# A change to a kernel

A Trainium2 kernel in raw Bass. Each change is traced through the code before it is run; then its result is given, and at the end why.

## The inputs

The reference program's inputs, by name, type and shape:

~~~text
x: float32 [64, 256, 256]
ctx_1024: float32 [64, 77, 256]
L0_xattn_wq: float32 [256, 1024]
L0_xattn_wk: float32 [256, 1024]
L0_xattn_wv: float32 [256, 1024]
L0_xattn_wo: float32 [1024, 256]
L0_xattn_norm_w: float32 [256]
L1_xattn_mq_w: float32 [16, 256, 16]
L1_xattn_mq_b: float32 [16, 16]
L1_xattn_mk_w: float32 [16, 256, 16]
L1_xattn_mk_b: float32 [16, 16]
L1_xattn_mv_w: float32 [16, 256, 16]
L1_xattn_mv_b: float32 [16, 16]
L1_xattn_m_proj_w: float32 [256, 256]
L1_xattn_m_proj_b: float32 [256]
L1_xattn_cq_w: float32 [16, 256, 16]
L1_xattn_cq_b: float32 [16, 16]
L1_xattn_ck_w: float32 [16, 256, 16]
L1_xattn_ck_b: float32 [16, 16]
L1_xattn_cv_w: float32 [16, 256, 16]
L1_xattn_cv_b: float32 [16, 16]
L1_xattn_c_proj_w: float32 [256, 256]
L1_xattn_c_proj_b: float32 [256]
L1_xattn_f_w1: float32 [256, 1024]
L1_xattn_f_b1: float32 [1024]
L1_xattn_f_w2: float32 [1024, 256]
L1_xattn_f_b2: float32 [256]
L1_xattn_ln1_g: float32 [256]
L1_xattn_ln1_b: float32 [256]
L1_xattn_ln2_g: float32 [256]
L1_xattn_ln2_b: float32 [256]
L1_xattn_ln3_g: float32 [256]
L1_xattn_ln3_b: float32 [256]
~~~

## The kernel

This version passes the check below. Parts that the changes do not touch are left out, as marked.

~~~python
from contextlib import ExitStack
import concourse.bass as bass
from concourse import mybir
ALU = mybir.AluOpType
ACT = mybir.ActivationFunctionType
AX_X = mybir.AxisListType.X
AX_XY = mybir.AxisListType.XY
F32 = mybir.dt.float32
F32R = mybir.dt.float32r
BF16 = mybir.dt.bfloat16
P = 128
EPS_RMS = 1e-6
EPS_LN = 1e-5
MASKED = -1e30
RINGS = {"bank": 8, "split": 1, "chain": 1, "max": 1, "summed": 1}
FIRST = 24
USES = {
    "stat": {"chain": 2}, "rms": {"chain": 3}, "norm": {}, "turn": {"bank": 1, "split": 1},
    "q0": {"bank": 1}, "k0": {"bank": 1}, "v0": {"bank": 1}, "ctx": {"bank": 1, "split": 1},
    "qs0": {"bank": 1, "max": 1, "summed": 1, "chain": 1}, "ln": {"chain": 2}, "mt": {"bank": 1},
    "tr0": {"bank": 1}, "pv0": {"bank": 1, "split": 1}, "wo": {"bank": 1},
    "ck": {"bank": 1}, "cv": {"bank": 1}, "q1": {"bank": 1}, "k1": {"bank": 1}, "v1": {"bank": 1},
    "qsA": {"bank": 4, "max": 4}, "qsB": {"bank": 4, "max": 4}, "qs2": {"bank": 4, "max": 4},
    "skA": {"bank": 4}, "skB": {"bank": 4}, "sk2": {"bank": 4},
    "pv": {"bank": 1, "split": 1}, "proj": {"bank": 1},
    "h": {"bank": 1, "chain": 1}, "f2": {"bank": 1},
}
LOOP_ORDER_TEXT = """
rms+ pv.1.1:6 v0.0-:2 proj.1.0:6 stat.2.0 tr0.1.1-:3 qs0.1.3-:7 tr0.0.0-:4 norm.2.0 qs0.0.2-:6 proj.1.1:5
v0.1-:4 pv0.1-:3 tr0.1.0-:2 qs0.1.2-:1 stat.2.1 norm.2.1 turn.2.0:6 turn.2.1:5 tr0.1.3-:0 pv0.0-:2 q1.2:5
norm.0+ turn.0+:3 tr0.0.2-:4 tr0.1.2-:0 tr0.0.3-:6 qs2.1:2541 pv0.3-:0 pv0.2-:3 q0.2+:7 qs2.0:6230 wo.0-:4
stat.1.0- norm.1.0- wo.1-:5 stat.1.1- q0.1+:4 ln.2 q0.0+:3 norm.1.1- mt.2:5 turn.1.0-:2 turn.1.1-:6
sk2.0:5170 sk2.1:6432 k1-:5 q1.1-:1 pv.2.0:2 pv.2.1:7 ck-:3 qsB.1-:6501 cv-:2 proj.2.1:3 proj.2.0:6 stat.3.0
ctx+:2 qsB.0-:0347 v1-:1 norm.3.0 k0.0+:5 turn.3.0:6 stat.3.1 k0.1+:2 norm.3.1 turn.3.1:1 qsA-:5437 ln.1-
h.0:6 h.1:2 q0.3+:0 qs0.0.1+:1 qs0.1.1+:3 h.3:2 h.2:4 mt.1-:6 tr0.0.1+:5 skA.0-:7601 qs0.0.0+:5 skB-:2734
f2.0:0 qs0.1.0+:4 qs0.0.3+:6 pv.1.0-:5 skA.1-:7231 f2.1:0
"""
ACT_ORDER_TEXT = """
pv.1.1 v0.0 tr0.1.1 tr0.0.0 qs0.1.3 qs0.0.2 v0.1 pv0.1 tr0.1.0 turn.2.0 turn.2.1 tr0.1.3 qs0.1.2 pv0.0 q1.2
turn.0 tr0.0.2 tr0.1.2 tr0.0.3 qs2.1/0 pv0.3 pv0.2 qs2.1/2 qs2.1/3 qs2.1/1 q0.2 qs2.0/0 qs2.0/3 qs2.0/2
qs2.0/1 ln.2 q0.1 q0.0 mt.2 turn.1.0 turn.1.1 sk2.0/0 sk2.0/3 sk2.0/1 sk2.0/2 sk2.1/0 sk2.1/3 sk2.1/2 sk2.1/1
k1 pv.2.0 q1.1 pv.2.1 ck qsB.1/0 cv qsB.1/2 qsB.1/3 ctx qsB.1/1 qsB.0/0 qsB.0/2 qsB.0/3 v1 k0.0 qsB.0/1
turn.3.0 k0.1 turn.3.1 qsA/0 qsA/1 qsA/2 qsA/3 ln.1 qs0.0.1 qs0.1.1 q0.3 mt.1 tr0.0.1 skA.0/0 skA.0/3 skA.0/2
skA.0/1 qs0.0.0 skB/0 skB/3 skB/2 skB/1 qs0.1.0 qs0.0.3 pv.1.0 skA.1/3 skA.1/2 skA.1/1 skA.1/0
"""
DVE_ORDER_TEXT = """
rms pv.1.1 proj.1.0 stat.2.0 qs0.1.3/0 qs0.0.2/0 norm.2.0 proj.1.1 stat.2.1 qs0.1.3/1 qs0.0.2/1 norm.2.1
norm.0 qs0.1.2/0 turn.2.0 turn.2.1 pv0.1 qs0.1.2/1 pv0.0 turn.0 qs2.1/0 qs2.1/2 qs2.1/3 qs2.1/1 pv0.3 pv0.2
qs2.0/0 qs2.0/3 qs2.0/2 qs2.0/1 wo.0 stat.1.0 norm.1.0 wo.1 stat.1.1 ln.2 norm.1.1 turn.1.0 turn.1.1 pv.2.0
pv.2.1 qsB.1/0 qsB.1/1 qsB.1/2 qsB.1/3 proj.2.1 proj.2.0 stat.3.0 ctx qsB.0/0 qsB.0/2 qsB.0/3 norm.3.0
stat.3.1 qsB.0/1 norm.3.1 turn.3.0 turn.3.1 qsA/0 qsA/1 qsA/2 qsA/3 h.0/0 h.0/1 h.1/0 h.1/1 qs0.0.1/0
qs0.1.1/0 ln.1 h.3/0 qs0.0.1/1 h.2/0 h.2/1 h.3/1 qs0.1.1/1 qs0.0.0/0 qs0.0.0/1 f2.0 qs0.1.0/0 qs0.0.3/0
qs0.1.0/1 qs0.0.3/1 pv.1.0 f2.1
"""
HEAD_ORDER_TEXT = """
# ... lines 56 to 58 left out
tr0.1.3@0:3 pv0.2@0:5 pv0.3@0:0 k0.0@1:7 wo.0@0:4 stat.1.0@0 wo.1@0:3 q0.1@1:2 k0.1@1:5 stat.1.1@0 norm.1.0@0
turn.1.0@0:1 norm.1.1@0 turn.1.1@0:6 q0.3@1:0 k1@0:7 q1.1@0:4 v1@0:3 qsA@0:2165 qsB.1@0:0743 q0.0@1:2 q0.2@1:1
qs0.0.1@1:6 qs0.1.1@1:5 qsB.0@0:0743 qs0.0.0@1:2 qs0.1.0@1:1 tr0.0.1@1:4 qs0.0.3@1:0 ln.1@0 mt.1@0:3 skB@0:6723
skA.0@0:1406 pv.1.0@0:5 skA.1@0:7231
"""
HEAD_ACT_ORDER_TEXT = """
ctx@0 k0.1@0 turn.0@0 k0.0@0 q0.2@0 q0.1@0 q0.0@0 qs0.0.1@0 qs0.1.0@0 qs0.0.0@0 qs0.1.1@0 v0.0@0 q0.3@0 v0.1@0
tr0.0.0@0 qs0.0.2@0 qs0.1.2@0 qs0.1.3@0 qs0.0.3@0 tr0.0.1@0 tr0.1.0@0 tr0.1.1@0 ck@0 tr0.1.2@0 tr0.0.2@0 pv0.0@0
pv0.1@0 tr0.0.3@0 tr0.1.3@0 ctx@1 pv0.2@0 turn.0@1 pv0.3@0 cv@0 k0.0@1 q0.1@1 turn.1.0@0 turn.1.1@0 k0.1@1 q0.3@1
k1@0 q1.1@0 v1@0 qsA@0/0 qsA@0/1 qsA@0/2 qsA@0/3 qsB.1@0/0 qsB.1@0/1 qsB.1@0/2 qsB.1@0/3 q0.0@1 qs0.0.1@1 q0.2@1
qsB.0@0/2 qsB.0@0/0 qsB.0@0/3 qsB.0@0/1 ln.1@0 qs0.0.0@1 qs0.1.0@1 mt.1@0 qs0.0.3@1 tr0.0.1@1 qs0.1.1@1 skB@0/0
skB@0/1 skB@0/2 skB@0/3 skA.0@0/0 skA.0@0/1 skA.0@0/2 skA.0@0/3 pv.1.0@0 skA.1@0/0 skA.1@0/1 skA.1@0/2 skA.1@0/3
"""
HEAD_DVE_ORDER_TEXT = """
rms@0 ctx@0 norm.0@0 turn.0@0 rms@1 qs0.0.1@0/0 qs0.0.0@0/0 qs0.1.0@0/0 qs0.1.1@0/0 qs0.0.1@0/1 norm.0@1
qs0.1.0@0/1 qs0.0.0@0/1 qs0.1.1@0/1 qs0.0.2@0/0 qs0.1.2@0/0 qs0.0.2@0/1 qs0.1.3@0/0 qs0.1.2@0/1 qs0.0.3@0/0
qs0.1.3@0/1 qs0.0.3@0/1 pv0.0@0 pv0.1@0 ctx@1 pv0.2@0 turn.0@1 pv0.3@0 wo.0@0 stat.1.0@0 norm.1.0@0 wo.1@0
stat.1.1@0 norm.1.1@0 turn.1.0@0 turn.1.1@0 qsA@0/0 qsA@0/1 qsA@0/2 qsB.1@0/0 qsB.1@0/1 qsB.1@0/2 qsB.1@0/3
qsA@0/3 qs0.0.1@1/0 qs0.1.1@1/0 qsB.0@0/2 qsB.0@0/0 qsB.0@0/1 qsB.0@0/3 qs0.0.0@1/0 qs0.1.0@1/0 qs0.0.1@1/1
ln.1@0 qs0.0.3@1/0 qs0.0.0@1/1 qs0.1.0@1/1 qs0.0.3@1/1 qs0.1.1@1/1 pv.1.0@0
"""
TAIL_ORDER_TEXT = """
tr0.1.1@1:1 qs0.1.3@1:2 pv.1.1@0:3 v0.1@1:4 proj.1.1@0:5 proj.1.0@0:6 tr0.1.0@1:7 tr0.0.0@1:0 rms@2 qs0.0.2@1:1
qs0.1.2@1:2 v0.0@1:3 stat.2.0@0 norm.2.0@0 stat.2.1@0 turn.2.0@0:4 pv0.0@1:5 norm.2.1@0 turn.2.1@0:7 turn.0@2:6
pv0.1@1:0 tr0.0.3@1:3 tr0.1.3@1:4 tr0.0.2@1:5 q1.2@0:7 pv0.3@1:1 qs2.1@0:4253 tr0.1.2@1:0 q0.2@2:7 q0.3@2:6
q0.1@2:0 pv0.2@1:2 qs2.0@0:1357 q0.0@2:4 wo.0@1:2 stat.1.0@1 norm.1.0@1 wo.1@1:7 ln.2@0 mt.2@0:3 turn.1.0@1:5
sk2.0@0:2146 sk2.1@0:0735 stat.1.1@1 ck@1:4 norm.1.1@1 turn.1.1@1:6 pv.2.0@0:1 k1@1:7 q1.1@1:2 v1@1:6
qsB.0@1:4105 qsA@1:7263 pv.2.1@0:1 cv@1:5 ctx@2:0 proj.2.1@0:1 proj.2.0@0:6 v0.1@2:0 k0.0@2:4 stat.3.0@0
norm.3.0@0 stat.3.1@0 qsB.1@1:6513 norm.3.1@0 qs0.0.1@2:0 qs0.1.1@2:7 qs0.0.0@2:4 qs0.1.0@2:2 k0.1@2:1
turn.3.1@0:7 tr0.0.0@2:4 turn.3.0@0:7 v0.0@2:3 h.3@0:5 h.1@0:7 h.0@0:2 ln.1@1 mt.1@1:6 qs0.0.2@2:5 skB@1:3410
tr0.0.1@2:6 tr0.1.0@2:2 qs0.1.2@2:0 tr0.1.1@2:7 qs0.0.3@2:6 h.2@0:3 skA.0@1:5470 f2.0@0:1 pv.1.0@1:2 skA.1@1:3650
f2.1@0:7 pv.1.1@1:4 pv0.1@2:1 proj.1.0@1:2 tr0.0.3@2:5 proj.1.1@1:0 pv0.0@2:3 stat.2.0@1 tr0.1.2@2:6 norm.2.0@1
tr0.0.2@2:7 qs0.1.3@2:4 stat.2.1@1 turn.2.0@1:1 norm.2.1@1 pv0.2@2:2 turn.2.1@1:5 tr0.1.3@2:0 q1.2@1:6 pv0.3@2:7
qs2.0@1:3145 qs2.1@1:2065 wo.0@2:7 stat.1.0@2 norm.1.0@2 wo.1@2:1 turn.1.0@2:4 ln.2@1 mt.2@1:5 stat.1.1@2
sk2.1@1:6702 norm.1.1@2 turn.1.1@2:1 sk2.0@1:3457 v1@2:1 k1@2:6 pv.2.0@1:2 pv.2.1@1:0 cv@2:7 q1.1@2:3
proj.2.0@1:5 proj.2.1@1:1 qsB.1@2:4620 stat.3.0@1 qsA@2:7351 norm.3.0@1 ck@2:2 turn.3.0@1:6 stat.3.1@1 norm.3.1@1
qsB.0@2:7654 turn.3.1@1:1 h.0@1:0 h.1@1:1 h.3@1:4 h.2@1:5 ln.1@2 mt.1@2:7 skB@2:0631 skA.0@2:2745 f2.0@1:1
pv.1.0@2:3 skA.1@2:0625 f2.1@1:7 pv.1.1@2:4 proj.1.0@2:1 proj.1.1@2:3 stat.2.0@2 norm.2.0@2 stat.2.1@2
turn.2.0@2:6 norm.2.1@2 turn.2.1@2:0 q1.2@2:5 qs2.0@2:2741 qs2.1@2:3605 ln.2@2 mt.2@2:4 sk2.1@2:7125 sk2.0@2:3604
pv.2.0@2:2 pv.2.1@2:7 proj.2.0@2:1 proj.2.1@2:4 stat.3.0@2 norm.3.0@2 stat.3.1@2 turn.3.0@2:3 norm.3.1@2
turn.3.1@2:0 h.2@2:5 h.0@2:6 h.1@2:2 h.3@2:7 f2.0@2:1 f2.1@2:4
"""
TAIL_ACT_ORDER_TEXT = """
tr0.1.1@1 qs0.1.3@1 pv.1.1@0 v0.1@1 tr0.1.0@1 tr0.0.0@1 v0.0@1 turn.2.0@0 pv0.0@1 turn.2.1@0 qs0.0.2@1 qs0.1.2@1
tr0.1.3@1 tr0.0.2@1 tr0.0.3@1 pv0.1@1 q1.2@0 turn.0@2 pv0.3@1 tr0.1.2@1 qs2.1@0/1 qs2.1@0/3 qs2.1@0/2 q0.2@2
qs2.1@0/0 pv0.2@1 qs2.0@0/3 qs2.0@0/1 qs2.0@0/2 qs2.0@0/0 ln.2@0 q0.0@2 q0.3@2 q0.1@2 mt.2@0 turn.1.0@1 sk2.0@0/2
sk2.0@0/3 sk2.0@0/1 sk2.1@0/1 sk2.0@0/0 turn.1.1@1 ck@1 pv.2.0@0 sk2.1@0/0 sk2.1@0/3 k1@1 q1.1@1 v1@1 sk2.1@0/2
qsB.0@1/1 qsB.0@1/3 qsB.0@1/2 pv.2.1@0 qsA@1/2 ctx@2 qsB.0@1/0 cv@1 qsA@1/3 v0.1@2 qsA@1/0 k0.0@2 qsA@1/1
qsB.1@1/2 qs0.1.1@2 qs0.0.0@2 turn.3.1@0 qsB.1@1/3 qsB.1@1/1 turn.3.0@0 qs0.1.0@2 qs0.0.1@2 qsB.1@1/0 ln.1@1
v0.0@2 tr0.0.0@2 k0.1@2 mt.1@1 qs0.0.2@2 skB@1/3 tr0.0.1@2 skB@1/0 skB@1/1 qs0.1.2@2 tr0.1.1@2 skB@1/2 tr0.1.0@2
qs0.0.3@2 skA.0@1/0 skA.0@1/3 skA.0@1/2 skA.0@1/1 pv.1.0@1 skA.1@1/2 skA.1@1/3 skA.1@1/0 skA.1@1/1 pv.1.1@1
pv0.1@2 tr0.0.3@2 pv0.0@2 tr0.1.2@2 tr0.0.2@2 turn.2.0@1 qs0.1.3@2 turn.2.1@1 pv0.2@2 tr0.1.3@2 q1.2@1 pv0.3@2
qs2.0@1/3 qs2.0@1/1 qs2.0@1/2 qs2.1@1/3 qs2.1@1/2 qs2.1@1/1 qs2.1@1/0 qs2.0@1/0 ln.2@1 turn.1.0@2 mt.2@1
sk2.1@1/1 turn.1.1@2 sk2.1@1/0 sk2.1@1/3 sk2.1@1/2 sk2.0@1/3 sk2.0@1/0 sk2.0@1/2 v1@2 sk2.0@1/1 k1@2 pv.2.0@1
pv.2.1@1 cv@2 q1.1@2 qsB.1@2/2 qsB.1@2/1 qsA@2/0 turn.3.0@1 qsA@2/2 qsB.1@2/0 qsA@2/3 qsB.1@2/3 turn.3.1@1
qsB.0@2/3 qsB.0@2/2 qsB.0@2/0 qsB.0@2/1 qsA@2/1 ln.1@2 ck@2 mt.1@2 skB@2/3 skB@2/2 skB@2/0 skB@2/1 skA.0@2/0
skA.0@2/3 skA.0@2/1 skA.0@2/2 pv.1.0@2 skA.1@2/1 skA.1@2/0 skA.1@2/3 skA.1@2/2 pv.1.1@2 turn.2.0@2 turn.2.1@2
q1.2@2 qs2.0@2/2 qs2.0@2/1 qs2.0@2/3 qs2.0@2/0 qs2.1@2/3 qs2.1@2/0 qs2.1@2/1 qs2.1@2/2 ln.2@2 mt.2@2 sk2.1@2/2
sk2.1@2/0 sk2.1@2/1 sk2.0@2/3 sk2.0@2/0 sk2.0@2/2 sk2.1@2/3 sk2.0@2/1 pv.2.0@2 pv.2.1@2 turn.3.0@2 turn.3.1@2
"""
TAIL_DVE_ORDER_TEXT = """
qs0.1.3@1/0 qs0.1.3@1/1 pv.1.1@0 rms@2 proj.1.1@0 proj.1.0@0 stat.2.0@0 stat.2.1@0 norm.2.0@0 norm.0@2 norm.2.1@0
turn.2.0@0 qs0.0.2@1/0 pv0.0@1 turn.2.1@0 qs0.1.2@1/0 qs0.0.2@1/1 qs0.1.2@1/1 pv0.1@1 turn.0@2 qs2.1@0/0
qs2.1@0/1 qs2.1@0/2 qs2.1@0/3 pv0.3@1 qs2.0@0/3 pv0.2@1 qs2.0@0/1 qs2.0@0/2 qs2.0@0/0 wo.0@1 stat.1.0@1 ln.2@0
norm.1.0@1 wo.1@1 stat.1.1@1 turn.1.0@1 norm.1.1@1 turn.1.1@1 pv.2.0@0 qsB.0@1/1 qsB.0@1/3 qsB.0@1/2 qsA@1/1
qsA@1/0 qsA@1/2 pv.2.1@0 qsA@1/3 qsB.0@1/0 ctx@2 proj.2.0@0 stat.3.0@0 proj.2.1@0 stat.3.1@0 norm.3.0@0
norm.3.1@0 qsB.1@1/1 qsB.1@1/2 qs0.0.1@2/0 qs0.1.1@2/0 qsB.1@1/0 qs0.0.0@2/0 qs0.1.0@2/0 qs0.1.1@2/1 qsB.1@1/3
qs0.0.0@2/1 turn.3.1@0 turn.3.0@0 qs0.1.0@2/1 h.3@0/0 h.3@0/1 ln.1@1 qs0.0.1@2/1 h.0@0/0 qs0.0.2@2/0 h.0@0/1
h.1@0/0 h.1@0/1 qs0.0.2@2/1 qs0.1.2@2/0 qs0.0.3@2/0 qs0.1.2@2/1 h.2@0/0 h.2@0/1 qs0.0.3@2/1 f2.0@0 pv.1.0@1
f2.1@0 pv.1.1@1 pv0.1@2 proj.1.0@1 stat.2.0@1 proj.1.1@1 stat.2.1@1 norm.2.0@1 qs0.1.3@2/0 pv0.0@2 norm.2.1@1
turn.2.0@1 qs0.1.3@2/1 turn.2.1@1 pv0.2@2 qs2.0@1/3 qs2.0@1/1 qs2.0@1/2 qs2.0@1/0 pv0.3@2 qs2.1@1/0 qs2.1@1/3
qs2.1@1/2 qs2.1@1/1 wo.0@2 stat.1.0@2 norm.1.0@2 wo.1@2 stat.1.1@2 ln.2@1 turn.1.0@2 norm.1.1@2 turn.1.1@2
pv.2.0@1 pv.2.1@1 proj.2.0@1 proj.2.1@1 stat.3.0@1 qsB.1@2/2 qsB.1@2/1 qsA@2/0 qsB.1@2/0 norm.3.0@1 qsA@2/2
qsA@2/1 turn.3.0@1 stat.3.1@1 qsA@2/3 qsB.1@2/3 norm.3.1@1 qsB.0@2/1 qsB.0@2/3 turn.3.1@1 qsB.0@2/2 qsB.0@2/0
h.0@1/0 h.0@1/1 h.1@1/0 h.1@1/1 ln.1@2 h.2@1/0 h.3@1/0 h.3@1/1 h.2@1/1 f2.0@1 pv.1.0@2 f2.1@1 pv.1.1@2 proj.1.0@2
proj.1.1@2 stat.2.0@2 stat.2.1@2 norm.2.0@2 norm.2.1@2 turn.2.0@2 turn.2.1@2 qs2.0@2/2 qs2.1@2/3 qs2.0@2/1
qs2.1@2/0 qs2.0@2/0 qs2.0@2/3 qs2.1@2/1 qs2.1@2/2 ln.2@2 pv.2.0@2 pv.2.1@2 proj.2.0@2 stat.3.0@2 proj.2.1@2
stat.3.1@2 norm.3.0@2 norm.3.1@2 turn.3.0@2 turn.3.1@2 h.2@2/0 h.2@2/1 h.0@2/0 h.0@2/1 h.1@2/0 h.3@2/0 h.3@2/1
h.1@2/1 f2.0@2 f2.1@2
"""
def step_of(word):
    name, *numbers = word.split(".")
    return (name, *map(int, numbers))
def steps(text):
    order, stages, banks = [], {}, {}
    for word in text.split():
        word, _, taken = word.partition(":")
        step = step_of(word.rstrip("+-"))
        order.append(step)
        stages[step] = {"+": 2, "-": 0}.get(word[-1], 1)
        banks[step] = [int(c) for c in taken]
    return order, stages, banks
def parts_of(text):
    items = []
    for word in text.split():
        word, _, part = word.partition("/")
        items.append((step_of(word), int(part) if part.isdigit() else part))
    return items
LOOP_ORDER, STAGES, BANKS = steps(LOOP_ORDER_TEXT)
class Plan:
    def __init__(self, pe, act, dve, banks):
        self.pe, self.act, self.dve, self.banks = pe, act, dve, banks
        self.steps = list(dict.fromkeys([*pe, *((x[0], x[2]) for x in (*act, *dve))]))
def tagged(text):
    for word in text.split():
        word, _, taken = word.partition(":")
        word, _, part = word.partition("/")
        name, _, tag = word.partition("@")
        yield step_of(name), int(part) if part else "", int(tag), [int(c) for c in taken]
def plan_of(pe_text, act_text, dve_text):
    return Plan([(step, tag) for step, _, tag, _ in tagged(pe_text)], [x[:3] for x in tagged(act_text)],
                [x[:3] for x in tagged(dve_text)], {(step, tag): taken for step, _, tag, taken in tagged(pe_text)})
LOOP = Plan([(step, STAGES[step]) for step in LOOP_ORDER], [(*x, STAGES[x[0]]) for x in parts_of(ACT_ORDER_TEXT)],
            [(*x, STAGES[x[0]]) for x in parts_of(DVE_ORDER_TEXT)], {(step, STAGES[step]): BANKS[step] for step in LOOP_ORDER})
HEAD = plan_of(HEAD_ORDER_TEXT, HEAD_ACT_ORDER_TEXT, HEAD_DVE_ORDER_TEXT)
TAIL = plan_of(TAIL_ORDER_TEXT, TAIL_ACT_ORDER_TEXT, TAIL_DVE_ORDER_TEXT)
# ... lines 175 to 209 left out
SUMMED = {1: ("qsA", "qsB"), 2: ("qs2",)}
CARRIED_SUMS = [step for step in LOOP_ORDER for k in SUMMED
                if step[0] in SUMMED[k] and (STAGES[step] + 1) % 3 < (STAGES["ln", k] + 1) % 3]
CARRIED = [(p, step) for step in LOOP_ORDER for p in sources(step) if (STAGES[p] + 1) % 3 < (STAGES[step] + 1) % 3]
# ... lines 214 to 221 left out
    for step, part, tag in plan.dve:
# ... lines 223 to 230 left out
def slot_uses(plan):
    uses = {r: [0] * n for r, n in RINGS.items()}
    for r, given in signals(plan).items():
        for _, _, s in given:
            uses[r][s] += 1
    return uses
class View:
    def __init__(self, of, past):
        self.of, self.past, self.seen = of, past, set()
    def next(self, step):
        self.seen.add(step)
        return self.of[step]
    def source(self, step):
        if step in self.of:
            return self.of[step]
        return self.past.of.get(step) if self.past else None
class Counts:
    def __init__(self, plan, before, batch, per_turn=None, turn=0, past=None, past_tags=None, settle=False):
# ... lines 249 to 264 left out
    def entry(self, step, tag):
        view = self.views[tag]
        return self.batch[tag], view.next(step), step[0], view
    def pe_steps(self):
        for step, tag in self.plan.pe:
            yield (step, *self.entry(step, tag))
    def act_items(self):
        for step, part, tag in self.plan.act:
            yield (step, part, *self.entry(step, tag))
    def dve_items(self):
        for step, part, tag in self.plan.dve:
            yield (step, part, *self.entry(step, tag))
    def taken_by(self, steps):
        return [(s, v) for view in self.views.values() for step in steps if step in view.of
                for s, v, _ in view.of[step]["bank"]]
def wait(eng, sem, value):
    if not (isinstance(value, int) and value < 1):
        eng.wait_ge(sem, value)
def decoder(nc, x, ctx, w, out):
    NB, T, C = x.shape
    S = ctx.shape[1]
    H = 16
    KT = C // P
    TT = T // P
# ... lines 289 to 291 left out
    MF = w["f1"].shape[1] // P
# ... lines 293 to 299 left out
    with ExitStack() as stack:
        def sb(name, shape, dt=F32):
            return stack.enter_context(nc.sbuf_tensor(name, shape, dt))
        def sem(name):
            return stack.enter_context(nc.semaphore(name))
        ps = stack.enter_context(nc.psum_tensor("ps", [P, 8, 512], F32))
# ... lines 306 to 315 left out
        parted = {n: nc.dram_tensor("parted_" + n, [2, P, M0, C], F32, kind="Internal").ap() for n in ("wo0", "f2")}
        wck = sb("wck", [P, KT, C])
        ident = sb("ident", [P, P])
# ... lines 319 to 368 left out
        full = [sem(f"full{i}") for i in range(RINGS["bank"])]
        free = [sem(f"free{i}") for i in range(RINGS["bank"])]
# ... lines 371 to 380 left out
        x1_ready, xr_ready = sem("x1_ready"), sem("xr_ready")
# ... lines 382 to 390 left out
        def bank(s):
            return ps[:, s, :]
        x_v = x.rearrange("b (t p) c -> b p t c", p=P)
        out_v = out.rearrange("b (t p) c -> b p t c", p=P)
        WEIGHTS = [("f1", 3, 2), ("f2", None, None), ("mq", 1, 0), ("mk", 1, 0), ("mv", 1, 0), ("cq", 2, 1),
                   ("cv", None, None), ("mp", None, None), ("cp", None, None), ("wv0", None, None), ("wq0", 0, None),
                   ("wo0", None, None)]
        MULTIPLIED = [n for n, _, s in WEIGHTS if s is not None or n in ("f2", "mp", "cp")]
        BIAS = {"mq": 0, "mk": 1, "mv": 2, "cq": 3}
        def staged(i):
            rows, cols = w[WEIGHTS[i][0]].shape
            return stage_w[i % 3][:, 0:rows // P * cols].rearrange("p (k n) -> p k n", n=cols)
        def pieces(i):
            n, g, _ = WEIGHTS[i]
            tiles = w[n].shape[0] // P
            return [slice(0, tiles)] if g is None else [slice(k, k + 1) for k in range(tiles)]
        def hidden_rows(k):
            return (xs if k < 4 else xr)[:, k // 2 % 2, k % 2 * P:(k % 2 + 1) * P]
        def orders(eng, run):
            run(Counts(HEAD, begin, (0, 1), settle=True))
            with eng.Fori(0, NB - 3) as i:
                run(Counts(LOOP, in_loop, (i + 1, i, i + 2), uses, i, Counts(LOOP, turn_before, None, uses, i), {0: 2, 1: 0}))
            run(Counts(TAIL, behind, (NB - 3, NB - 2, NB - 1), past=Counts(LOOP, last_turn, None), past_tags={0: 0, 1: 2}))
        def probs_slot(step, r):
            n = step[0]
            if n == "tr0":
                return probs0[:, 2 * r + step[2] % 2, :]
            return probs1[:, (4 if n == "skB" or n == "sk2" and step[1] == 0 else 0) + r, :]
        def rows_of_four(t, g):
            if t == 0:
                return rows0[:, g % 2, :]
            return q0T[:, 2 * g:2 * g + 2, :].rearrange("p a q -> p (a q)")[:, 0:4 * S]
        def norm_place(k, b, t):
            return (2, b * 2 + t + 1) if k == 1 else (1, b * 4 + 2 * k - 4 + t + 1)
# ... lines 425 to 439 left out
        def _(sp):
            small = [(gain, "gains"), (shift, "shifts"), (bias, "biases")]
            def store_parts(n):
                i = [m for m, _, _ in WEIGHTS].index(n)
                sp.wait_ge(w_free[i % 3], i // 3 + 1)
                sp.dma_start(parted[n][0], tail_h[:].bitcast(F32)).then_inc(parts_out, 16)
                sp.dma_start(parted[n][1], tail_l[:].bitcast(F32)).then_inc(parts_out, 16)
# ... lines 447 to 479 left out
            def x_at(tensor, b):
                if isinstance(b, int):
                    return tensor[b]
                return tensor[bass.ds(b, 1)].rearrange("a p t c -> (a p) t c")
            def context_at(b):
                return ctx[b] if isinstance(b, int) else ctx[bass.ds(b, 1)].rearrange("a s c -> (a s) c")
            orders(sp, run)
            sp.wait_ge(y_stored, 16 * NB + 16)
        @block.gpsimd
        def _(pool):
            nc.gpsimd.memset(ident[:], 0.0).then_inc(consts_made, 1)
            nc.gpsimd.memset(causal[:], 0.0).then_inc(consts_made, 1)
            nc.gpsimd.memset(minus_half[:], -0.5).then_inc(consts_made, 1)
# ... lines 493 to 500 left out
            pool.wait_ge(consts_made, 8)
            nc.gpsimd.tensor_copy(identb[:], ident[:]).then_inc(consts_made, 1)
            def inverse_root(stage, ready, ts):
                pool.wait_ge(stat_ready[stage], ready)
                nc.gpsimd.tensor_tensor(rstd[:, stage, ts], veps[:, stage, ts], minus_half[:, ts],
                                        ALU.pow).then_inc(rstd_ready[stage], 1)
            def load_parts(kind):
                n = "wo0" if kind == "wo" else "f2"
                nc.gpsimd.dma_start(tail_h[:], parted[n][0]).then_inc(tail_in[kind], 16)
                nc.gpsimd.dma_start(tail_l[:], parted[n][1]).then_inc(tail_in[kind], 16)
            def run(part):
                for step, b, u, n, c in part.pe_steps():
# ... lines 513 to 529 left out
                    if n in ("wo", "f2") and (n, 1 - step[1]) in c.seen:
                        done = {s: v for st in c.of if st[0] == n for s, v, _ in c.of[st]["bank"]}
                        for s, v in done.items():
                            pool.wait_ge(full[s], v)
                        nc.gpsimd.tensor_tensor(passed[:], minus_half[:], minus_half[:], ALU.mult)
                        if isinstance(b, int):
# ... lines 536 to 540 left out
        def _(act):
            def copy(o, i):
                return nc.scalar.copy(o, i)
            def landed(u, j=0):
                s, v, _ = u["bank"][j]
                act.wait_ge(full[s], v)
                return s
            def value_columns(dst, src, s):
                for e in range(2):
                    ins = copy(dst[:, :, 2 * D1 * e:2 * D1 * e + D1],
                               src.rearrange("p (g e d) -> p e g d", e=2, d=D1)[:, e])
                ins.then_inc(free[s], 1)
            def exponential_sums(u, j, w, heads, width, signal=None):
                (s, _, _), (_, _, total) = u["bank"][j], u["max"][j]
                act.wait_ge(maxed, total)
                for i, (t, h) in enumerate(heads):
                    scores = bank(s)[:, i * width:(i + 1) * width]
                    ins = nc.scalar.activation(scores, scores, ACT.Exp, bias=negmax[w][:, t, h:h + 1],
                                               accum_out=sums[w][:, t, h:h + 1])
                ins.then_inc(signal or free[s], 1)
            def summed(c, reader):
                found = [(st in c.of, c.source(st)) for st in LOOP_ORDER if st[0] in SUMMED[reader[1]]]
                taken = [u for _, u in sorted((x for x in found if x[1]), key=lambda x: (x[0], x[1]["place"]))]
                last = {}
                for of in taken:
                    for s, v, _ in of["bank"]:
                        last[s] = v
                for s, v in last.items():
                    act.wait_ge(free[s], v)
            def pair_keys(dst, s, width, which):
                for m in range(KT):
                    for e in range(2):
                        ins = nc.scalar.activation(dst[:, m, e, :], bank(s)[:, m * width:(m + 1) * width], ACT.Identity,
                                                   bias=kbias[:, which, m, e:e + 1], scale=parity[:, e:e + 1])
                ins.then_inc(free[s], 1)
            def run(part):
                for step, r, b, u, n, c in part.act_items():
# ... lines 578 to 581 left out
                    elif n == "q0":
                        s = landed(u)
                        copy(q0T[:, 2 * step[1]:2 * step[1] + 2, :],
                             bank(s).rearrange("p (a b) -> p a b", b=T)).then_inc(free[s], 1)
                    elif n == "k0":
                        s = landed(u)
                        for e in range(2):
                            es = slice(D0 * e, D0 * e + D0)
                            ins = copy(k0bd[es, 4 * step[1]:4 * step[1] + 4, e, :],
                                       bank(s)[es, 0:4 * S].rearrange("p (a b) -> p a b", b=S))
                        ins.then_inc(free[s], 1)
                    elif n == "v0":
                        s = landed(u)
                        copy(v0[0:S, 512 * step[1]:512 * step[1] + 512], bank(s)[0:S, :]).then_inc(free[s], 1)
                    elif n == "cv":
                        s = landed(u)
# ... lines 598 to 612 left out
                    elif n == "mt":
                        s = landed(u)
                        copy(maxT[:], bank(s)[:, 0:T]).then_inc(free[s], 1)
                    elif n == "tr0":
                        s, (t, g) = landed(u), step[1:]
                        dst = probs0[0:S, g % 2::2, :].rearrange("p e (a q) -> p a e q", q=T)
                        copy(dst[:, :, :, t * P:(t + 1) * P],
                             bank(s)[0:S, :].rearrange("p (a e q) -> p a e q", a=2, e=2)).then_inc(free[s], 1)
                    elif n == "sk2":
                        s = landed(u, r)
                        nc.scalar.activation(probs_slot(step, r)[0:S], bank(s)[0:S, :], ACT.Exp).then_inc(free[s], 1)
                    elif n in ("skA", "skB"):
                        s = landed(u, r)
                        nc.scalar.activation(probs_slot(step, r), bank(s), ACT.Exp).then_inc(free[s], 1)
                    elif n == "q1":
                        s = landed(u)
                        for m in range(KT):
                            ins = nc.scalar.activation(q1T[:, m, :], bank(s)[:, m * T:(m + 1) * T], ACT.Identity,
                                                       bias=qbias[:, step[1] - 1, m:m + 1], scale=float(D1) ** -0.5)
                        ins.then_inc(free[s], 1)
                    elif n == "k1":
                        pair_keys(k1bd, landed(u), T, 0)
                    elif n == "ck":
                        pair_keys(kcbd, landed(u), S, 1)
                if part.settle:
                    for s, v in part.taken_by(CARRIED_SUMS):
                        act.wait_ge(free[s], v)
            act.wait_ge(consts_in, 16 * 4)
            for i, (n, g, s) in enumerate(WEIGHTS):
# ... lines 642 to 655 left out
        def _(dve):
            steps = [0]
            def done(ins):
                steps[0] += 1
                ins.then_inc(setup_step, 1)
                dve.wait_ge(setup_step, steps[0])
# ... lines 662 to 708 left out
            def link(u, j, ins):
                _, v, _ = u["chain"][j]
                ins.then_inc(chain, 1)
                dve.wait_ge(chain, v)
# ... lines 713 to 729 left out
            def normalise(src, stage, value, dst, tiles=range(TT)):
                dve.wait_ge(rstd_ready[stage], value)
                for t in tiles:
                    if stage == 0:
                        ins = nc.vector.tensor_scalar(dst[:, t, :], src[:, t, :], rstd[:, 0, t:t + 1], None, ALU.mult)
                    else:
                        ins = nc.vector.tensor_scalar(dst[:, t, :], src[:, t, :], mv[:, stage, t, 0:1],
                                                      rstd[:, stage, t:t + 1], ALU.subtract, ALU.mult)
                ins.then_inc(norm_ready[stage], 1)
            def low_part(u, j, hi, lo, a, b, rows=P):
                (s, _, _), (_, _, n) = u["bank"][j], u["split"][j]
                dve.wait_ge(hi_done, n)
                src = bank(s)[0:rows, 0:a * b].rearrange("p (a b) -> p a b", b=b)
                nc.vector.tensor_tensor(lo, src, hi, ALU.subtract).then_inc(free[s], 1)
            def maxima(u, j, dst, heads, width):
                s, v, _ = u["bank"][j]
                dve.wait_ge(full[s], v)
                nc.vector.tensor_reduce(dst, bank(s)[:, 0:heads * width].rearrange("p (h k) -> p h k", h=heads),
                                        AX_X, ALU.max, negate=True).then_inc(maxed, 1)
            def run(part):
                for step, r, b, u, n, c in part.dve_items():
# ... lines 751 to 753 left out
                    elif n == "stat":
                        k, t = step[1:]
                        (s, v, _), = c.of[("wo", t) if k == 1 else ("proj", k - 1, t)]["bank"]
                        dve.wait_ge(free[s], v)
                        statistics(u, x1 if k == 1 else xs, 2 if k == 1 else 1, EPS_LN, range(t, t + 1))
                    elif n == "norm":
# ... lines 760 to 765 left out
                    elif n in ("turn", "ctx", "pv", "pv0"):
                        hi, lo, rows, cols = split_tile(step)
                        if n == "ctx":
                            (s, v, _), = u["bank"]
                            dve.wait_ge(full[s], v)
                            dve.sem_inc(c_used, 1)
                            dve.wait_ge(hi_done, u["split"][0][2])
# ... lines 773 to 777 left out
                    elif n == "qs0":
# ... lines 779 to 786 left out
                        nc.vector.tensor_tensor(rows_of_four(t, g).rearrange("p (h k) -> p h k", h=4),
                                                bank(s)[:, 0:4 * S].rearrange("p (h k) -> p h k", h=4),
                                                over[:, t, hs].unsqueeze(2).to_broadcast([P, 4, S]),
                                                ALU.mult).then_inc(free[s], 1)
                    elif n == "qs2":
                        maxima(u, r, negmax[1][:, step[1], :].rearrange("p (m r e) -> p r m e", m=KT, e=2)[:, r], 4, S)
# ... lines 793 to 804 left out
                    elif n == "wo":
                        (s, v, _), = u["bank"]
                        t = step[1]
                        dve.wait_ge(full[s], v)
                        dve.wait_ge(xres_in, b * 16 + 16)
                        nc.vector.tensor_tensor(x1[:, t, :], bank(s)[:, 0:C], x1[:, t, :],
                                                ALU.add).then_inc(free[s], 1)
                    elif n == "proj":
                        k, t = step[1:]
                        (s, v, _), = u["bank"]
                        dve.wait_ge(full[s], v)
                        if k == 1:
                            dve.wait_ge(x1_ready, b * 2 + t + 1)
# ... lines 818 to 821 left out
                        nc.vector.tensor_tensor(xs[:, t, :], bank(s)[:, 0:C], (x1 if k == 1 else xr)[:, t, :],
                                                ALU.add).then_inc(free[s], 1)
                        if k == 1 and ("proj", 1, 1 - t) in c.seen:
                            for tile in range(TT):
                                (s, v, _), = c.of[("proj", 1, tile)]["bank"]
                                dve.wait_ge(free[s], v)
                            dve.sem_inc(x1_used, 1)
                    elif n == "h":
                        (s, v, _), = u["bank"]
                        dve.wait_ge(full[s], v)
                        for m in range(2) if r == 0 else ():
                            k = 2 * step[1] + m
# ... lines 834 to 839 left out
                        for m in range(2):
                            k = 2 * step[1] + m
                            ins = nc.vector.scalar_tensor_tensor(out=hTl[:, k, :], in0=bank(s)[:, m * T:(m + 1) * T],
                                                                 scalar=minus_bias[:, k:k + 1],
                                                                 in1=hTh[:, k, :].bitcast(F32), op0=ALU.max,
                                                                 op1=ALU.subtract)
                        ins.then_inc(free[s], 1)
                    elif n == "f2":
                        (s, v, _), = u["bank"]
                        t = step[1]
                        dve.wait_ge(full[s], v)
                        dve.wait_ge(xr_ready, b * 4 + 3 + t)
                        nc.vector.tensor_tensor(y[:, t, :], bank(s)[:, 0:C], xr[:, t, :],
# ... lines 853 to 858 left out
        def _(pe):
# ... lines 860 to 873 left out
                if n in ("mp", "cp", "f2"):
                    e = ("mp", "cp", "f2").index(n)
                    pe.wait_ge(rows_spread, 1 if n == "f2" else 2)
                    for k in range(src.shape[1]):
                        rows = hidden_rows(k) if n == "f2" else z[:, e, k * P:(k + 1) * P]
                        ins = pe.matmul(ps[:, 1 + e, 0:C], rows, src[:, k, :], start=(k == 0), stop=(k == src.shape[1] - 1))
                    ins.then_inc(bias_products, 1)
                pe.drain().then_inc(w_bias, 1)
            for _ in range(30):
                pe.wait_ge(consts_in, 16 * 4)
            pe.wait_ge(consts_ready, 1)
            pe.wait_ge(plain_in, 32)
            for bank_full in full:
                pe.sem_inc(bank_full, FIRST)
            def take_bank(u, j=0):
                s, v, _ = u["bank"][j]
                wait(pe, free[s], v - 1)
                return s
            def landed(c, u, reader):
                last = {}
                found = [(st in c.of, c.source(st)) for st in sources(reader)]
                for _, taken in sorted((x for x in found if x[1]), key=lambda x: (x[0], x[1]["place"])):
                    for s, v, _ in taken["bank"]:
                        last[s] = v
                for s, v in last.items():
                    if s not in [x[0] for x in u["bank"][:1]]:
                        pe.wait_ge(free[s], v)
            def three(o, lh, ll, rh, rl, first, last):
                pe.matmul(o, lh, rh, start=first, stop=False)
                pe.matmul(o, lh, rl, start=False, stop=False)
                return pe.matmul(o, ll, rh, start=False, stop=last)
            def turn_tiles(s, src, tiles=range(TT)):
                for k in range(KT):
                    for t in tiles:
                        at = k * len(tiles) + t - tiles[0]
                        ins = pe.transpose(bank(s)[:, at * P:(at + 1) * P],
                                           src[:, t, k * P:(k + 1) * P], ident[:])
                return ins
            def columns_product(u, name, m0, th, tl):
                s = take_bank(u)
                for m in range(2):
                    for k in range(KT):
                        ws = slice((m0 + m) * P, (m0 + m + 1) * P)
                        ins = three(bank(s)[:, m * T:(m + 1) * T], wh[name][:, k, ws], wl[name][:, k, ws],
                                    th[:, k, :], tl[:, k, :], k == 0, k == KT - 1)
                ins.then_inc(full[s], 1)
            def rows_product(u, name, tiles, th, tl):
                s = take_bank(u)
                for i, t in enumerate(tiles):
                    ts = slice(t * P, (t + 1) * P)
                    for k in range(KT):
                        ins = three(bank(s)[:, i * C:(i + 1) * C], th[:, k, ts], tl[:, k, ts],
                                    wh[name][:, k, :], wl[name][:, k, :], k == 0, k == KT - 1)
                ins.then_inc(full[s], 1)
            def tail_product(u, th, tl, t):
                s = take_bank(u)
                ts = slice(t * P, (t + 1) * P)
                for k in range(M0):
                    ins = three(bank(s)[:, 0:C], th[:, k, ts], tl[:, k, ts], tail_h[:, k, :], tail_l[:, k, :],
                                k == 0, k == M0 - 1)
                ins.then_inc(full[s], 1)
            def run(part):
                for step, b, u, n, c in part.pe_steps():
                    if n == "turn":
                        g = step[1]
                        s = take_bank(u)
                        if g == 0:
                            pe.wait_ge(norm_ready[0], b + 1)
                            ins = turn_tiles(s, xin)
                        else:
                            t = step[2]
                            place, count = norm_place(g, b, t)
                            pe.wait_ge(norm_ready[place], count)
                            ins = turn_tiles(s, z1 if g == 1 else z, range(t, t + 1))
                        ins.then_inc(full[s], 1)
                    elif n == "ctx":
                        s = take_bank(u)
                        pe.wait_ge(c_in, b * 16 + 16)
                        for k in range(KT):
                            ins = pe.transpose(bank(s)[:, k * S:(k + 1) * S], cin[0:S, k * P:(k + 1) * P],
                                               ident[0:S, 0:S])
                        ins.then_inc(full[s], 1)
                    elif n == "q0":
                        landed(c, u, step)
                        columns_product(u, "wq0", 2 * step[1], xTh, xTl)
                    elif n in ("k0", "ck"):
                        landed(c, u, step)
                        s = take_bank(u)
                        ms = range(4 * step[1], 4 * step[1] + 4) if n == "k0" else range(KT)
                        wt = wk0 if n == "k0" else wck
                        for j, m in enumerate(ms):
                            for k in range(KT):
                                ins = pe.matmul(bank(s)[:, j * S:(j + 1) * S], wt[:, k, m * P:(m + 1) * P],
                                                cT[:, k, :], start=(k == 0), stop=(k == KT - 1))
                        ins.then_inc(full[s], 1)
                    elif n in ("v0", "cv"):
                        landed(c, u, step)
                        s = take_bank(u)
                        name, cols = ("wv0", slice(512 * step[1], 512 * step[1] + 512)) if n == "v0" else ("cv", slice(0, C))
                        for k in range(KT):
                            ins = three(bank(s)[0:S, 0:cols.stop - cols.start], cTh[:, k, :], cTl[:, k, :],
                                        wh[name][:, k, cols], wl[name][:, k, cols], k == 0, k == KT - 1)
                        ins.then_inc(full[s], 1)
                    elif n == "qs0":
                        t, g = step[1:]
                        s = take_bank(u)
                        landed(c, u, step)
                        for j in range(2):
                            m = 2 * g + j
                            ins = pe.matmul(bank(s)[:, j * 2 * S:(j + 1) * 2 * S], q0T[:, m, t * P:(t + 1) * P],
                                            k0bd[:, m, :, :], start=True, stop=True)
                        ins.then_inc(full[s], 1)
                    elif n == "qs2":
                        t = step[1]
                        landed(c, u, step)
                        for m in range(KT):
                            for r in range(4):
                                s = take_bank(u, r) if m == 0 else u["bank"][r][0]
                                rs = slice(32 * r, 32 * r + 32)
                                ins = pe.matmul(bank(s)[:, m * 2 * S:(m + 1) * 2 * S], q1T[rs, m, t * P:(t + 1) * P],
                                                kcbd[rs, m, :, :], start=True, stop=True)
                                if m == KT - 1:
                                    ins.then_inc(full[s], 1)
                    elif n in ("qsA", "qsB"):
                        landed(c, u, step)
                        for m in range(KT) if n == "qsA" else step[1:2]:
                            for r in range(4):
                                s = take_bank(u, r) if n == "qsB" or m == 0 else u["bank"][r][0]
                                rs = slice(32 * r, 32 * r + 32)
                                if n == "qsA":
                                    pe.matmul(bank(s)[:, m * 2 * P:(m + 1) * 2 * P], q1T[rs, m, 0:P], k1bd[rs, m, :, 0:P],
                                              start=(m == 0), stop=False, skip_group_check=True)
                                else:
                                    pe.matmul(bank(s), q1T[rs, m, P:2 * P], k1bd[rs, m, :, :], start=True,
                                              stop=False, skip_group_check=True)
                        for s, _, _ in u["bank"]:
                            heads = 4 if n == "qsA" else 2
                            diagonal = bank(s).rearrange("p (h k) -> p h k", h=heads)[:, :, 512 // heads - P:]
                            pe.matmul(diagonal, identb[:], causal[:].unsqueeze(1).to_broadcast([P, heads, P]),
                                      start=False, stop=True, skip_group_check=True).then_inc(full[s], 1)
                    elif n == "mt":
                        s = take_bank(u)
                        pe.wait_ge(m_ready[step[1]], b + 1)
                        for t in range(TT):
                            ins = pe.transpose(bank(s)[:, t * P:(t + 1) * P], mparts[:, t, :, :, :]
                                               .rearrange("p g a h -> p (g a h)").bitcast(F32), ident[:])
                        ins.then_inc(full[s], 1)
                    elif n == "tr0":
                        t, g = step[1:]
                        s = take_bank(u)
                        landed(c, u, step)
                        for j in range(4):
                            ins = pe.transpose(bank(s)[0:S, j * P:(j + 1) * P], rows_of_four(t, g)[:, j * S:(j + 1) * S],
                                               ident[:])
                        ins.then_inc(full[s], 1)
                    elif n == "sk2":
                        m = step[1]
                        landed(c, u, step)
                        for e in range(2):
                            for r in range(4):
                                s, rs = take_bank(u, r) if e == 0 else u["bank"][r][0], slice(32 * r, 32 * r + 32)
                                h = 8 * m + 2 * r + e
                                pe.matmul(bank(s)[0:S, e * T:(e + 1) * T], head_of32[rs, h:h + 1].to_broadcast([32, S]),
                                          maxT[rs, :], start=(e == 0), stop=False, skip_group_check=True)
                        for e in range(2):
                            for r in range(4):
# ... lines 1040 to 1042 left out
                                if e == 1:
                                    ins.then_inc(full[s], 1)
                    elif n in ("skA", "skB"):
                        landed(c, u, step)
# ... lines 1047 to 1060 left out
                        for j, (m, e) in enumerate(heads):
                            for r in range(4):
# ... lines 1063 to 1065 left out
                                if j == len(heads) - 1:
                                    ins.then_inc(full[s], 1)
                    elif n == "pv0":
                        i = step[1]
                        s = take_bank(u)
                        landed(c, u, step)
                        for j in range(2):
                            for e in range(2):
                                h = 4 * i + 2 * j + e
                                ins = pe.matmul(bank(s)[D0 * e:D0 * e + D0, j * T:(j + 1) * T], v0[0:S, D0 * h:D0 * h + D0],
                                                probs_slot(("tr0", 0, i), e)[0:S, j * T:(j + 1) * T], start=True, stop=True)
                        ins.then_inc(full[s], 1)
                    elif n == "pv":
                        k, m = step[1:]
                        s = take_bank(u)
                        landed(c, u, step)
                        for e in range(2):
                            for r in range(4):
                                rows = slice(32 * r, 32 * r + 32)
                                h = 8 * m + 2 * r + e
                                if k == 1:
                                    p = probs_slot(("skA", m), r)[:, e * T:(e + 1) * T]
                                    lhs = v1[:, 0, h // 2, D1 * e:D1 * e + 32]
                                else:
                                    p = probs_slot(("sk2", m), r)[0:S, e * T:(e + 1) * T]
                                    lhs = vc[0:S, h // 2, D1 * e:D1 * e + 32]
                                ins = pe.matmul(bank(s)[rows, 0:T], lhs, p, start=(e == 0), stop=(k == 2 and e == 1),
                                                skip_group_check=True)
                        for e in range(2 if k == 1 else 0):
                            for r in range(4):
                                rows = slice(32 * r, 32 * r + 32)
                                h = 8 * m + 2 * r + e
                                p = probs_slot(("skB",), r)[:, (2 * m + e) * P:(2 * m + e + 1) * P]
                                ins = pe.matmul(bank(s)[rows, P:T], v1[:, 1, h // 2, D1 * e:D1 * e + 32], p, start=False,
                                                stop=(e == 1), skip_group_check=True)
                        ins.then_inc(full[s], 1)
                    elif n == "wo":
                        landed(c, u, step)
                        if not isinstance(b, int) or b:
                            pe.wait_ge(tail_in["wo"], b * 32)
                        tail_product(u, coTh, coTl, step[1])
                    elif n == "q1":
                        landed(c, u, step)
                        if step[1] == 1:
                            columns_product(u, "mq", 0, z1Th, z1Tl)
                        else:
                            columns_product(u, "cq", 0, zTh, zTl)
                    elif n == "k1":
                        landed(c, u, step)
                        columns_product(u, "mk", 0, z1Th, z1Tl)
                    elif n == "v1":
                        landed(c, u, step)
                        rows_product(u, "mv", range(TT), z1Th, z1Tl)
                    elif n == "proj":
                        k, t = step[1:]
                        landed(c, u, step)
                        rows_product(u, "mp" if k == 1 else "cp", range(t, t + 1), zTh, zTl)
                    elif n == "h":
                        landed(c, u, step)
                        columns_product(u, "f1", 2 * step[1], zTh, zTl)
                    elif n == "f2":
                        landed(c, u, step)
                        pe.wait_ge(tail_in["f2"], b * 32 + 32)
                        tail_product(u, hTh, hTl, step[1])
                if part.settle:
                    for s, v in part.taken_by([step for step, _ in CARRIED]):
                        pe.wait_ge(free[s], v)
            orders(pe, run)
def kernel(**inputs):
    import numpy as np
    import concourse.bacc as bacc
    from concourse.bass_utils import run_bass_kernel_spmd
    g = {k.replace("L1_xattn_", "").replace("L0_xattn_", "L0_"): np.asarray(v) for k, v in inputs.items()}
    heads = lambda a: np.ascontiguousarray(a.transpose(1, 0, 2).reshape(a.shape[1], -1))
    cols = lambda *vs: np.ascontiguousarray(
        np.stack([v.reshape(-1, P) for v in vs]).transpose(2, 0, 1))
    arrays = {
        "x": g["x"], "ctx": g["ctx_1024"],
        "wq0": g["L0_wq"], "wk0": g["L0_wk"], "wv0": g["L0_wv"], "wo0": g["L0_wo"],
        "mq": heads(g["mq_w"]), "mk": heads(g["mk_w"]), "mv": heads(g["mv_w"]), "mp": g["m_proj_w"],
        "cq": heads(g["cq_w"]), "ck": heads(g["ck_w"]), "cv": heads(g["cv_w"]), "cp": g["c_proj_w"],
        "f1": g["f_w1"], "f2": g["f_w2"],
        "gains": cols(g["L0_norm_w"], g["ln1_g"], g["ln2_g"], g["ln3_g"]),
        "shifts": cols(g["ln1_b"], g["ln2_b"], g["ln3_b"]),
        "biases": cols(*(g[n].reshape(-1) for n in ("mq_b", "mk_b", "mv_b", "cq_b", "ck_b", "cv_b"))),
        "f1b": np.ascontiguousarray(g["f_b1"].reshape(-1, P).T),
        "rows": np.stack([g["m_proj_b"], g["c_proj_b"], g["f_b2"]]),
    }
# ... lines 1154 to 1156 left out
    for name, arr in arrays.items():
        aps[name.removesuffix("_dram")] = nc.dram_tensor(name, arr.shape, mybir.dt.from_np(arr.dtype), kind="ExternalInput").ap()
    out = nc.dram_tensor("out", g["x"].shape, F32, kind="ExternalOutput").ap()
# ... lines 1160 to 1163 left out
~~~

## The check

Each version is built for the chip and then run in the instruction-level simulator with its race detector on. The run must end, and the outputs must be finite and agree with the reference within bounds. A version can fail by a data race, a semaphore race, a deadlock, NaN or inf, wrong values, a read of memory that it has not written, or a refusal by the build. The simulator fills memory that was never written with NaN and refuses most reads of bytes that still belong to an earlier tile. The race detector takes semaphore waits and drains, with what follows from them, as order. Queue order serves between TensorE's matmuls and transposes, except in the row-tile case below; on another engine it does not order a compute instruction's write after an earlier compute instruction's read, whatever the distance. It also counts as data races, when nothing orders them, two engines on one PSUM bank and 32-partition quadrant, reads included; two matmuls from different row tiles of one tiling mode into one bank and quadrant; and two Pool instructions in which different Q7 cores both read or both write the same 16 partitions, the cores being counted from each operand's start partition. A wait on an engine's compute instruction covers its earlier compute instructions. Most reads of SBUF or PSUM bytes last written under another tensor's name are refused, padding included.

## Change 1, to the kernel above

~~~diff
--- before.py
+++ after.py
@@ -898,6 +898,9 @@
                 for s, v in last.items():
                     if s not in [x[0] for x in u["bank"][:1]]:
                         pe.wait_ge(free[s], v)
+            def keep_busy(s, count):
+                for _ in range(count):
+                    pe.matmul(bank(s)[:, 320:448], ident[:], ident[:], start=True, stop=True, skip_group_check=True)
             def three(o, lh, ll, rh, rl, first, last):
                 pe.matmul(o, lh, rh, start=first, stop=False)
                 pe.matmul(o, lh, rl, start=False, stop=False)
@@ -994,6 +997,8 @@
                                                 kcbd[rs, m, :, :], start=True, stop=True)
                                 if m == KT - 1:
                                     ins.then_inc(full[s], 1)
+                        if isinstance(b, int) and b == NB - 1 and (n, 1 - t) in c.seen:
+                            keep_busy(u["bank"][0][0], 60)
                     elif n in ("qsA", "qsB"):
                         landed(c, u, step)
                         for m in range(KT) if n == "qsA" else step[1:2]:
@@ -1120,6 +1125,8 @@
                         k, t = step[1:]
                         landed(c, u, step)
                         rows_product(u, "mp" if k == 1 else "cp", range(t, t + 1), zTh, zTl)
+                        if isinstance(b, int) and b == NB - 1 and (n, k, 1 - t) in c.seen:
+                            keep_busy(u["bank"][0][0], 16)
                     elif n == "h":
                         landed(c, u, step)
                         columns_product(u, "f1", 2 * step[1], zTh, zTl)
~~~

### Trace

1. The hunks:
- Hunk 1 adds `keep_busy(s, count)`: `count` fp32 matmuls, `ident` by `ident`, into `bank(s)[:, 320:448]`. It covers partitions 0-127 and 128 columns, has no wait and no increment, and uses `start=True`.
- Hunk 2 calls it with 60 after the second `qs2` step of the last batch, on the first of that step's four banks.
- Hunk 3 calls it with 16 after the second tile of `proj` 1 and of `proj` 2 in the last batch, on that step's bank.

2. Operand legality in hunk 1. `ident` is `sb("ident", [P, P])`, so F32, K=128 and M=128. The output runs from column 320 to 447 of 512, inside one 2 KiB bank, and goes to PSUM as fp32. `ident` is written by Pool during setup, and the PE has already used it in `pe.transpose` calls, for example `turn_tiles`, long before the tail. Nothing unwritten is read, and no operand breaks a hardware rule.

3. Do the guards ever fire? In the loop `b` comes from the `Fori` index, so `isinstance(b, int)` is false. HEAD has batches (0, 1). TAIL has `(NB - 3, NB - 2, NB - 1)`, so tag 2 gives the int `NB - 1`. `View.next` adds each step to `seen`, one view per tag.
- The TAIL PE order has `proj.1.0@2:1`, then `proj.1.1@2:3`. At the second, `("proj", 1, 0)` is in `c.seen`, so 16 matmuls go to bank 3.
- It then has `qs2.0@2:2741`, then `qs2.1@2:3605`. At the second, `("qs2", 0)` is seen, so 60 matmuls go to bank 3.
- It then has `proj.2.0@2:1`, then `proj.2.1@2:4`, so 16 matmuls go to bank 4.
The calls do run, three times.

4. Does `start=True` spoil accumulated data? It clears the bits of the bank on the written quadrants, not the data. At each call site every group in that bank has already been issued in full: `rows_product` ends its K loop with `k == KT - 1`, and each `qs2` product is start and stop in one matmul. Nothing later adds to an open group there, and the next taker issues its own start. Finished values in columns 0 to 255 stay as they are. KT is 2, since the `qs2` maxima cover 4 heads as m times e, so C is 256 and `proj` occupies columns 0-255. No byte of `proj` is overwritten.

5. Is the bank still PE's own when `proj.1.1@2` calls `keep_busy(3, 16)`? `rows_product` ends with `ins.then_inc(full[s], 1)` on the last product matmul. The 16 extra matmuls are issued after that instruction. DVE does `dve.wait_ge(full[s], v)` and, after an `x1_ready` wait, reads `bank(s)[:, 0:C]` in `tensor_tensor(xs[:, t, :], ...)` with `.then_inc(free[s], 1)`. The count `v` is met by the product's own increment, which covers that matmul and its predecessors only. Nothing makes DVE wait for the 16 that follow, and `keep_busy` has no `free[s]` wait that would put it after DVE's read.

6. Do disjoint columns save it? DVE reads columns 0-255 on all four quadrants of bank 3, and PE writes columns 320-447 on the same four quadrants of bank 3. The Trainium skill's PSUM page states that a TensorE write and a VectorE read on one bank and quadrant collide even at disjoint columns. The check counts exactly that pair as a race. The `x1_ready` wait concerns the residual, not these PE instructions, and a few lines of `proj` are left out on the DVE side; they could not name the extra matmuls, which signal nothing. A wait on a later PE instruction would cover them, but the next PE steps (`turn.2.0@2`) need `norm_ready` from statistics that follow the `proj` sums. DVE cannot wait on those first without a cycle.

7. The `qs2.1@2` call meets the same thing in bank 3. `if m == KT - 1: ins.then_inc(full[s], 1)` has fired before the 60 matmuls. `maxima` waits on `full[s]` and reduces from the bank, then `exponential_sums` on ACT waits for `maxed` and rewrites the scores in place. Both are unordered against PE's 60 writes. Whether 4*S columns also reach 320 depends on S; the bank conflict does not need it.

8. `proj.2.1@2` in bank 4 repeats step 5, with DVE's residual add reading bank 4.

9. Could something else be met earlier? No semaphore count changes, so neither a deadlock nor a semaphore race is introduced. Reuse of bank 3 by a later PE step is in queue order. The first fault reached is the pair at `proj.1.1@2`: PE's `keep_busy` writes against DVE's read of bank 3, with no wait between them. The forecast is a data race reported on a PSUM bank.

Verdict before the run: it fails with a data race (chance of passing: 4 in 100).

### Result

The version failed with a data race.

~~~text
PsumBankConflict: PSUM bank conflict (core 0): DVE READ(ps) and the earlier PE WRITE(ps) both use PSUM bank 3, partitions 0-31, and nothing orders them: the earlier instruction is PE instruction #37492 and engine DVE is only synchronized with PE instructions through #37482.
Prior Instruction I-6472 :  PE Matmult out=[dt.float32@ps_set+1856:[[4096, 128], [1, 128]]] in=[dt.float32@ident_set:[[128, 128], [1, 128]], dt.float32@ident_set:[[128, 128], [1, 128]]] start_tensor_calc=True stop_tensor_calc=True tile_size=(128, 128) tile_position=(0, 0) 
Current Instruction I-3008 : DVE TensorTensor wait:S[xr_ready]>=252 out=[dt.float32@xs_set+256:[[512, 128], [1, 256]]] in=[dt.float32@ps_set+1536:[[4096, 128], [1, 256]], dt.float32@x1_set+256:[[512, 128], [1, 256]]] op=AluOpType.add  update:S[free3]++1
~~~

## Trying a fix

Steps 5 and 6 found it: the write at `ps_set+1856` is bank 3, column 320, PE #37492; DVE I-3008 reads `ps_set+1536` while synchronized only through #37482. The fillers need a bank the PE owns. The calls in steps 7 and 8 repeat the slip.

~~~diff
--- before.py
+++ after.py
@@ -947,4 +947,6 @@
                             t = step[2]
                             place, count = norm_place(g, b, t)
+                            if isinstance(b, int) and b == NB - 1 and g > 1 and t == 0:
+                                keep_busy(s, 16)
                             pe.wait_ge(norm_ready[place], count)
                             ins = turn_tiles(s, z1 if g == 1 else z, range(t, t + 1))
@@ -998,6 +1000,4 @@
                                 if m == KT - 1:
                                     ins.then_inc(full[s], 1)
-                        if isinstance(b, int) and b == NB - 1 and (n, 1 - t) in c.seen:
-                            keep_busy(u["bank"][0][0], 60)
                     elif n in ("qsA", "qsB"):
                         landed(c, u, step)
@@ -1019,4 +1019,6 @@
                     elif n == "mt":
                         s = take_bank(u)
+                        if isinstance(b, int) and b == NB - 1 and step[1] == 2:
+                            keep_busy(s, 60)
                         pe.wait_ge(m_ready[step[1]], b + 1)
                         for t in range(TT):
@@ -1126,6 +1128,4 @@
                         landed(c, u, step)
                         rows_product(u, "mp" if k == 1 else "cp", range(t, t + 1), zTh, zTl)
-                        if isinstance(b, int) and b == NB - 1 and (n, k, 1 - t) in c.seen:
-                            keep_busy(u["bank"][0][0], 16)
                     elif n == "h":
                         landed(c, u, step)
~~~

The fillers now run after `take_bank` in `turn.2.0@2`, `turn.3.0@2` and `mt.2@2`, the PE steps that follow the three products. Earlier readers of banks 6, 3 and 4 are past through `free`, and new readers wait for the `full` increment issued after the fillers. No count changes and no wait is added. The remaining risk is a reader of those banks in left-out lines that `free` does not cover, but the transposes already rely on the same order. Chance of passing: 94 in 100.

The patched version passed the check.

The run confirms the patched order under the check; it was not run on a chip, and no hunk was tested alone. This cures the fault: every filler call stays, with its 16 or 60 matmuls, between `take_bank` and the step's own `full` increment. The 60 now wait for bank 4, which `qs2.0@2` used, so they no longer start directly behind `qs2.1@2`. The printed lines show no further place to mend.

## Why change 1 failed

A count on `full[s]` covers the PE instructions up to the one that carries the increment, and none behind it. By the check's rule and the Trainium skill's PSUM page, disjoint columns do not separate two engines in one bank and quadrant. Before the change, no PE write in the printed steps entered a bank between its `full` increment and the next `take_bank`. A chip would be harmed too when the accesses overlap: `PSUM_COLLISION`, and mostly wrong data for the reader.

The trace in hindsight. The forecast was right, by the true cause. Step 5 decided it, and step 6 closed the disjoint-column escape; both hold.

The result bears out step 6 on the left-out `proj` lines. The DVE instruction carries a wait on `xr_ready` that the printed `k == 1` lines do not show, and it does not order the pair. The `xs_set+256` and `x1_set+256` operands fit tile 1 of `proj` 1, as step 9 forecast, and the 256 columns fit step 4's C of 256.

The further faults of steps 7 and 8 (`qs2.1@2` in bank 3, `proj.2.1@2` in bank 4) were not shown by a run of their own. The patched version has neither, since its fillers take bank 4 in `mt.2@2` and bank 3 in `turn.3.0@2`, each behind `take_bank`. Step 7's question about 4*S is answered by the input list: `ctx_1024` gives S = 77, so 4*S is 308 and does not reach 320.

To carry over. When matmuls are added after a PE step, check whether they write a bank whose `full` increment has already been issued and whose readers the PE has not since waited for. The reader's wait on that increment does not cover them, and disjoint columns in the same bank and quadrant do not help.
